# A change to a kernel

A Trainium2 kernel in Tile for eight cores. Each change is traced through the code before it is run; then its result is given, and at the end why.

## The inputs

From the reference program:

~~~python
kernel_name = 'mk_flamingo_gated_d1_seqx_r8_c1f298'
~~~

The reference program's inputs, by name, type and shape, before any split over the cores:

~~~text
x: bfloat16 [32, 64, 256]
ctx_2048: bfloat16 [32, 64, 256]
g_xattn: bfloat16 [1]
g_ffn: bfloat16 [1]
L0_xattn_Wq: bfloat16 [256, 256]
L0_xattn_bq: bfloat16 [256]
L0_xattn_Wkv: bfloat16 [256, 512]
L0_xattn_bkv: bfloat16 [512]
L0_xattn_Wp: bfloat16 [256, 256]
L0_xattn_bp: bfloat16 [256]
L0_ffn_router_weight: bfloat16 [8, 256]
L0_ffn_gate_up_proj: bfloat16 [8, 352, 256]
L0_ffn_down_proj: bfloat16 [8, 256, 176]
L0_ffn_sh_gate_w: bfloat16 [704, 256]
L0_ffn_sh_up_w: bfloat16 [704, 256]
L0_ffn_sh_down_w: bfloat16 [256, 704]
L0_ffn_shared_gate_w: bfloat16 [1, 256]
~~~

## The kernel

This version passes the check below.

~~~python
import numpy as np
import concourse.bass as bass
from concourse import mybir
from concourse.kernels.custom_comms.mesh import tile_mesh_allgather_device, tile_mesh_alltoall_device
AF = mybir.ActivationFunctionType
ALU = mybir.AluOpType
AX = mybir.AxisListType
ENG = mybir.EngineType
F32 = mybir.dt.float32
F16 = mybir.dt.float16
BF = mybir.dt.bfloat16
GROUPS = [list(range(8))]
CORE = ("core_a", "core_b", "hbm")
MAGIC = 12582912.0
NT = 16
LEAD = 7
def input_shard_spec():
    return {
        "L0_xattn_Wq": (None, CORE),
        "L0_xattn_bq": (CORE,),
    }
def kernel(tc, ins, outs):
    nc = tc.nc
    x = ins["x"][:, :, :].rearrange("b s d -> (b s) d")
    ctx = ins["ctx_2048"][:, :, :].rearrange("b s d -> (b s) d")
    out = outs[0][:, :, :].rearrange("b s d -> (b s) d")
    Wq, bq = ins["L0_xattn_Wq"], ins["L0_xattn_bq"]
    Wkv, bkv = ins["L0_xattn_Wkv"], ins["L0_xattn_bkv"]
    Wp, bp = ins["L0_xattn_Wp"], ins["L0_xattn_bp"]
    rw, gup, dwn = ins["L0_ffn_router_weight"], ins["L0_ffn_gate_up_proj"], ins["L0_ffn_down_proj"]
    sg, su, sd = ins["L0_ffn_sh_gate_w"], ins["L0_ffn_sh_up_w"], ins["L0_ffn_sh_down_w"]
    sgw = ins["L0_ffn_shared_gate_w"]
    pid = nc.partition_id()
    cst_np = np.zeros((128, 257), np.float32)
    cst_np[:, 0:128] = np.eye(128)
    for h in range(2):
        for d in range(16):
            cst_np[h * 16 + d, 128 + h * 32 + d] = 1.0
    cst_np[64:, 256] = 255.0
    cst_d = nc.inline_tensor(cst_np, name="cst_c")
    dd = nc.dram_tensor("down_cols", [256, 2176], BF)
    with (
        tc.sbuf_pool(name="const", bufs=1) as cp,
        tc.sbuf_pool(name="work", bufs=2) as wp,
        tc.sbuf_pool(name="epool", bufs=11) as ep,
        tc.psum_pool(name="ps1", bufs=2) as ps1,
        tc.psum_pool(name="ps2", bufs=3) as ps2,
        tc.psum_pool(name="ps3", bufs=1) as ps3,
    ):
        ctxT = cp.tile([128, 2, 2048], BF, name="ctxT")
        xT = cp.tile([128, 2, 2048], BF, name="xT")
        sqT = cp.tile([128, 2, 2048], BF, name="sqT")
        wkv = cp.tile([128, 2, 64], BF, name="wkv")
        bkv_s = cp.tile([128, 64], BF, name="bkv_s")
        wq = cp.tile([128, 2, 32], BF, name="wq")
        cst = cp.tile([128, 257], F32, name="cst")
        bqb = cp.tile([128, 32], BF, name="bqb")
        gts = cp.tile([128, 2], BF, name="gts")
        bpb = cp.tile([128, 256], BF, name="bpb")
        wps = cp.tile([128, 2, 256], BF, name="wps")
        rws = cp.tile([9, 256], BF, name="rws")
        xown = cp.tile([128, 2, 256], BF, name="xown")
        wgT = cp.tile([128, 2, 2112], BF, name="wgT")
        wuT = cp.tile([128, 2, 2112], BF, name="wuT")
        dT = cp.tile([128, 17, 256], BF, name="dT")
        ident = cst[:, 0:128]
        nc.vector.memset(bkv_s[:], 0.0)
        def tr(eng, dst, src, r0, r1):
            eng.dma_start_transpose(out=dst[:, :, r0:r1], in_=src[r0:r1, :])
        tbl = cp.tile([1, 1], F32, name="tbl")
        nc.vector.memset(tbl[:], 0.0)
        xh = cp.tile([128, 2, 256], BF, name="xh")
        tr(nc.sync, ctxT, ctx, 0, 512)
        with nc.allow_non_contiguous_dma(reason="column slices of the kv weights"):
            for p in range(2):
                nc.scalar.dma_start(
                    out=wkv[:, :, p * 32 : p * 32 + 32],
                    in_=Wkv[:, bass.ds(pid * 32 + p * 256, 32)].rearrange("(k p) n -> p k n", p=128),
                )
            nc.scalar.dma_start(
                out=bkv_s[0:1, :],
                in_=bkv[:].rearrange("(p n) -> p n", p=2)[:, bass.ds(pid * 32, 32)].unsqueeze(0),
            )
        nc.scalar.activation(tbl[:], tbl[:], AF.Sqrt)
        nc.gpsimd.dma_start(out=wq[:], in_=Wq[:, :].rearrange("(k p) n -> p k n", p=128))
        nc.gpsimd.dma_start(out=xh[:], in_=x[0:256, :].rearrange("(t p) d -> p t d", p=128))
        nc.gpsimd.dma_start(out=cst[:], in_=cst_d[:, :])
        nc.gpsimd.dma_start(out=bqb[:], in_=bq[:].partition_broadcast(128))
        tr(nc.sync, xT, x, 0, 256)
        tr(nc.sync, ctxT, ctx, 512, 1024)
        tr(nc.sync, ctxT, ctx, 1024, 1536)
        tr(nc.sync, ctxT, ctx, 1536, 2048)
        tr(nc.sync, xT, x, 256, 1024)
        tr(nc.sync, xT, x, 1024, 2048)
        nc.sync.dma_start(out=gts[:, 0:1], in_=ins["g_xattn"][:].partition_broadcast(128))
        nc.sync.dma_start(out=gts[:, 1:2], in_=ins["g_ffn"][:].partition_broadcast(128))
        nc.sync.dma_start(out=rws[0:8, :], in_=rw[:, :])
        nc.sync.dma_start(out=rws[8:9, :], in_=sgw[:, :])
        nc.sync.dma_start(out=bpb[:], in_=bp[:].partition_broadcast(128))
        nc.sync.dma_start(out=wps[:], in_=Wp[:, :].rearrange("(k p) n -> p k n", p=128))
        for g in range(2):
            nc.sync.dma_start(out=xown[:, g, :], in_=x[bass.ds(pid * 128 + g * 1024, 128), :])
        nc.sync.dma_start(
            out=dd[:, 0:1408].rearrange("h (e i) -> h e i", e=8), in_=dwn[:, :, :].rearrange("e h i -> h e i")
        )
        nc.sync.dma_start(out=dd[:, 1408:2112], in_=sd[:, :])
        nc.sync.dma_start(out=dd[:, 2112:2176], in_=sd[:, 0:64])
        for e in range(8):
            nc.sync.dma_start_transpose(out=wgT[:, :, e * 176 : (e + 1) * 176], in_=gup[e, 0:176, :])
            nc.sync.dma_start_transpose(out=wuT[:, :, e * 176 : (e + 1) * 176], in_=gup[e, 176:352, :])
        nc.sync.dma_start_transpose(out=wgT[:, :, 1408:2112], in_=sg[:, :])
        nc.sync.dma_start_transpose(out=wuT[:, :, 1408:2112], in_=su[:, :])
        nc.sync.dma_start_transpose(out=dT[:], in_=dd[:, :])
        zer = cp.tile([128, 512], BF, name="zer")
        nc.vector.memset(zer[:], 0.0)
        sel0 = cp.tile([128, 128], BF, name="sel0")
        nc.vector.memset(sel0[:], 0.0)
        nc.vector.memset(sel0[0:1, :], 1.0)
        ones32 = cp.tile([32, 128], F32, name="ones32")
        nc.vector.memset(ones32[:], 1.0)
        o256 = cp.tile([128, 128], BF, name="o256")
        nc.vector.memset(o256[:], 1.0 / 256.0)
        k1024 = cp.tile([128, 1], F16, name="k1024")
        nc.vector.memset(k1024[:], 1024.0)
        one16 = cp.tile([128, 1], BF, name="one16")
        nc.vector.memset(one16[:], 1.0 / 256.0)
        mhalf = cp.tile([128, NT], F32, name="mhalf")
        nc.vector.memset(mhalf[:], -0.5)
        Kn = cp.tile([128, NT, 2, 64], BF, name="Kn")
        Qn = cp.tile([128, NT, 2, 64], BF, name="Qn")
        nc.gpsimd.memset(Kn[:, :, :, 50:64], 0.0)
        nc.gpsimd.memset(Kn[:, :, :, 48:50], 1.0)
        nc.gpsimd.memset(Qn[:, :, :, 48:64], 0.0)
        Vst = cp.tile([128, NT, 128], F16, name="Vst")
        nc.gpsimd.memset(Vst[:, :, 64:128], 1.0)
        for h in range(2):
            nc.gpsimd.memset(Vst[:, :, h * 32 + 16 : h * 32 + 32], 0.0)
        identb = cp.tile([128, 128], BF, name="identb")
        bq4 = cp.tile([128, 32], F32, name="bq4")
        wc = cp.tile([128, 2, 32], F32, name="wc")
        wch = cp.tile([128, 2, 2, 33], BF, name="wch")
        cms = cp.tile([128, 32], F32, name="cms")
        nc.vector.memset(wch[:, 0, :, 32:33], 1.0 / 256.0)
        nc.vector.memset(wch[:, 1, :, 32:33], 0.0)
        KT = cp.tile([128, 2048], BF, name="KT")
        ks = cp.tile([128, NT, 64], F32, name="ks")
        rs = cp.tile([128, NT], F32, name="rs")
        qs = cp.tile([128, NT, 34], F32, name="qs")
        QT1 = cp.tile([128, 2048], BF, name="QT1")
        QT2 = cp.tile([128, 2048], BF, name="QT2")
        svc = cp.tile([128, 2], F32, name="svc")
        vof = cp.tile([128, 1], F32, name="vof")
        tg = cp.tile([128, 2], F32, name="tg")
        rwT = cp.tile([128, 2, 9], F32, name="rwT")
        osend = [cp.tile([128, 8, 18], F32, name=f"osend{g}") for g in range(2)]
        orecv = [cp.tile([128, 8, 18], F32, name=f"orecv{g}") for g in range(2)]
        def quant(src, dst, n, order, name, te):
            sh = [128, n, 2, 16]
            lo_at, hi2_at = (16, 32) if order == "k" else (32, 16)
            am, sc, ri = (cp.tile([128, n, 2], F32, name=f"{v}{name}") for v in ("am", "sc", "ri"))
            qi, qh = (cp.tile(sh, F32, name=f"{v}{name}") for v in ("qi", "qh"))
            nc.vector.tensor_reduce(am[:], src, AX.X, ALU.max, apply_absolute_value=True)
            yield
            nc.vector.tensor_scalar(sc[:], am[:], 1.0 / 127.0, 1e-8, ALU.mult, ALU.max)
            yield
            nc.vector.reciprocal(ri[:], sc[:])
            yield
            te.tensor_tensor(qi[:], src, ri[:].unsqueeze(3).to_broadcast(sh), ALU.mult)
            yield
            nc.vector.tensor_scalar(qi[:], qi[:], MAGIC, MAGIC + 127.0, ALU.add, ALU.min)
            yield
            nc.vector.tensor_scalar(qi[:], qi[:], MAGIC - 127.0, MAGIC, ALU.max, ALU.subtract)
            yield
            hi = dst[:, :, :, 0:16]
            scb = sc[:].unsqueeze(3).to_broadcast(sh)
            if te is nc.vector:
                nc.vector.tensor_tensor(hi, qi[:], scb, ALU.mult)
            te.tensor_tensor(qh[:], qi[:], scb, ALU.mult)
            yield
            if te is not nc.vector:
                nc.scalar.copy(hi, qh[:])
                yield
            te.tensor_tensor(dst[:, :, :, lo_at : lo_at + 16], qh[:], hi, ALU.subtract)
            nc.scalar.copy(dst[:, :, :, hi2_at : hi2_at + 16], hi)
            yield
        def run(*gens, steps=None):
            gens = list(gens)
            n = 0
            while gens and (steps is None or n < steps):
                for g in list(gens):
                    try:
                        next(g)
                    except StopIteration:
                        gens.remove(g)
                n += 1
        V = {}
        def k_proj(q):
            pool, tag = (ps1, "s1") if q < 2 else (ps2, "s2")
            kv = pool.tile([128, 4, 64], F32, tag=tag, name="kvp")
            for j in range(4):
                t = q * 4 + j
                for k in range(2):
                    nc.tensor.matmul(
                        kv[:, j, :], ctxT[:, k, t * 128 : (t + 1) * 128], wkv[:, k, :], start=(k == 0), stop=False
                    )
                nc.tensor.matmul(kv[:, j, :], sel0[:], bkv_s[:], start=False, stop=True)
            nc.scalar.copy(ks[:, q * 4 : q * 4 + 4, :], kv[:])
        def k_quant(q):
            src = ks[:, q * 4 : q * 4 + 4, 0:32].rearrange("p t (h d) -> p t h d", h=2)
            return quant(src, Kn[:, q * 4 : q * 4 + 4, :, :], 4, "k", f"k{q}", nc.vector)
        def k_trans(q):
            tp = ps2.tile([128, 512], BF, tag="s2", name="ktp")
            for j in range(4):
                nc.tensor.transpose(
                    tp[:, j * 128 : (j + 1) * 128], Kn[:, q * 4 + j, :, :].rearrange("p h c -> p (h c)"), identb[:]
                )
            nc.scalar.copy(KT[:, q * 512 : (q + 1) * 512], tp[:])
        def squares(t0, n):
            c = slice(t0 * 128, (t0 + n) * 128)
            if t0 == 2:
                nc.gpsimd.tensor_tensor(sqT[:, :, c], xT[:, :, c], xT[:, :, c], ALU.mult)
            else:
                nc.scalar.activation(sqT[:, :, c], xT[:, :, c], AF.Square)
        def q_proj(t0, n):
            qp = ps2.tile([128, n, 34], F32, tag="s2", name="qp")
            for j in range(n):
                c = slice((t0 + j) * 128, (t0 + j + 1) * 128)
                for k in range(2):
                    for s in range(2):
                        nc.tensor.matmul(
                            qp[:, j, 0:33],
                            xT[:, k, c],
                            wch[:, s, k, :],
                            start=(k == 0 and s == 0),
                            stop=(k == 1 and s == 1),
                        )
            for j in range(n):
                c = slice((t0 + j) * 128, (t0 + j + 1) * 128)
                for k in range(2):
                    nc.tensor.matmul(qp[:, j, 33:34], sqT[:, k, c], one16[:], start=(k == 0), stop=(k == 1))
            nc.scalar.copy(qs[:, t0 : t0 + n, :], qp[:])
        def q_norm(t0, n):
            te = nc.gpsimd
            sl = slice(t0, t0 + n)
            m2 = cp.tile([128, n], F32, name=f"m2{t0}")
            v = cp.tile([128, n], F32, name=f"v{t0}")
            mean = qs[:, sl, 32]
            te.tensor_tensor(m2[:], mean, mean, ALU.mult)
            te.tensor_tensor(v[:], qs[:, sl, 33], m2[:], ALU.subtract)
            te.tensor_scalar(v[:], v[:], 0.0, 1e-5, ALU.max, ALU.add)
            nc.scalar.activation(m2[:], v[:], AF.Sqrt)
            yield
            nc.vector.reciprocal(rs[:, sl], m2[:])
            q = cp.tile([128, n, 32], F32, name=f"qn{t0}")
            te.tensor_tensor(q[:], qs[:, sl, 0:32], rs[:, sl].unsqueeze(2).to_broadcast([128, n, 32]), ALU.mult)
            te.tensor_tensor(q[:], q[:], bq4[:].unsqueeze(1).to_broadcast([128, n, 32]), ALU.add)
            yield
            src = q[:].rearrange("p t (h d) -> p t h d", h=2)
            yield from quant(src, Qn[:, sl, :, :], n, "q", f"q{t0}", te)
        def q_stats():
            st = cp.tile([128, 2, 6], F32, name="qst")
            mv = cp.tile([128, 2, 2], F32, name="qmv")
            nc.vector.bn_stats(st[:, 0, :], xh[:, 0, :])
            yield
            nc.vector.bn_stats(st[:, 1, :], xh[:, 1, :])
            yield
            for j in range(2):
                nc.vector.bn_aggr(mv[:, j, :], st[:, j, :])
            yield
            ve = cp.tile([128, 2], F32, name="qve")
            nc.vector.tensor_scalar(ve[:], mv[:, :, 1], 1e-5, None, ALU.add)
            nc.gpsimd.tensor_tensor(rs[:, 0:2], ve[:], mhalf[:, 0:2], ALU.pow)
            yield
        def q_weights(cm):
            nc.vector.tensor_copy(cms[:], cm[:])
            yield
            nc.vector.tensor_tensor(wc[:], wq[:], cms[:].unsqueeze(1).to_broadcast([128, 2, 32]), ALU.subtract)
            yield
            nc.vector.tensor_scalar(wc[:], wc[:], 0.25, None, ALU.mult)
            yield
            nc.vector.tensor_copy(wch[:, 0, :, 0:32], wc[:])
            yield
            nc.vector.tensor_tensor(wch[:, 1, :, 0:32], wc[:], wch[:, 0, :, 0:32], ALU.subtract)
            yield
        def q_first():
            qp = ps2.tile([128, 2, 32], F32, tag="s2", name="qp0")
            for j in range(2):
                c = slice(j * 128, (j + 1) * 128)
                for k in range(2):
                    for w in range(2):
                        nc.tensor.matmul(
                            qp[:, j, :],
                            xT[:, k, c],
                            wch[:, w, k, 0:32],
                            start=(k == 0 and w == 0),
                            stop=(k == 1 and w == 1),
                        )
            q = cp.tile([128, 2, 32], F32, name="qn0")
            V["q0"] = (qp, q)
        def q_first_quant():
            qp, q = V["q0"]
            for j in range(2):
                nc.vector.scalar_tensor_tensor(q[:, j, :], qp[:, j, :], rs[:, j : j + 1], bq4[:], ALU.mult, ALU.add)
            yield
            src = q[:].rearrange("p t (h d) -> p t h d", h=2)
            yield from quant(src, Qn[:, 0:2, :, :], 2, "q", "q0", nc.vector)
        def q_trans(t0, n):
            tp = ps2.tile([128, n * 128], BF, tag="s2", name="qtp")
            for j in range(n):
                nc.tensor.transpose(
                    tp[:, j * 128 : (j + 1) * 128], Qn[:, t0 + j, :, :].rearrange("p h c -> p (h c)"), identb[:]
                )
            nc.scalar.copy(QT1[:, t0 * 128 : (t0 + n) * 128], tp[:])
        def v_scale(part):
            if part == 0:
                V["vam"] = vam = cp.tile([128, 32], F32, name="vam")
                nc.vector.tensor_reduce(
                    vam[:], ks[:, :, 32:64].rearrange("p t c -> p c t"), AX.X, ALU.max, apply_absolute_value=True
                )
                return
            vam = V["vam"]
            vp = ps3.tile([128, 512], F32, tag="acc", name="vp")
            nc.tensor.transpose(vp[0:32, 0:128], vam[:], ident)
            V["vp"] = vp
        def v_bcast(part):
            if part == 1:
                vp2 = ps3.tile([128, 512], F32, tag="acc", name="vp2")
                nc.tensor.matmul(vp2[:, 0:32], ones32[:], V["dg"][:], start=True, stop=True)
                nc.tensor.matmul(vp2[:, 32:33], cst[0:32, 128:256], V["sv"][:], start=True, stop=True)
                V["rvb"] = rvb = cp.tile([128, 33], F32, name="rvb")
                nc.scalar.copy(rvb[:], vp2[:, 0:33])
                return
            V["sv"] = sv = cp.tile([32, 1], F32, name="sv")
            nc.vector.tensor_reduce(sv[:], V["vp"][0:32, 0:128], AX.X, ALU.max)
            nc.vector.tensor_scalar(sv[:], sv[:], 1.0 / 127.0, 1e-8, ALU.mult, ALU.max)
            rv = cp.tile([32, 1], F32, name="rv")
            nc.vector.reciprocal(rv[:], sv[:])
            dg = cp.tile([32, 32], F32, name="dg")
            nc.vector.tensor_scalar(dg[:], cst[0:32, 0:32], rv[:], None, ALU.mult)
            V["dg"] = dg
        def v_scaled():
            rvb = V["rvb"]
            vq = cp.tile([128, NT, 32], F32, name="vq")
            nc.gpsimd.tensor_tensor(
                vq[:], ks[:, :, 32:64], rvb[:, 0:32].unsqueeze(1).to_broadcast([128, NT, 32]), ALU.mult
            )
            nc.gpsimd.tensor_tensor(svc[:, 0:1], rvb[:, 32:33], cst[:, 256:257], ALU.add)
            nc.gpsimd.tensor_scalar(svc[:, 1:2], rvb[:, 32:33], -1.0, 0.0, ALU.mult, ALU.add)
            V["vq"] = vq
        def v_round():
            vq = V["vq"]
            nc.vector.tensor_scalar(vq[:], vq[:], MAGIC, MAGIC + 127.0, ALU.add, ALU.min)
            for h in range(2):
                nc.vector.tensor_scalar(
                    Vst[:, :, h * 32 : h * 32 + 16],
                    vq[:, :, h * 16 : h * 16 + 16],
                    MAGIC - 127.0,
                    MAGIC,
                    ALU.max,
                    ALU.subtract,
                )
        def v_sum():
            vsp = ps3.tile([128, 512], F32, tag="acc", name="vsp")
            for t in range(NT):
                nc.tensor.matmul(vsp[:, 0:1], Vst[:, t, :], k1024[:], start=(t == 0), stop=(t == NT - 1))
            nc.scalar.activation(vof[:], vsp[:, 0:1], AF.Identity, scale=svc[:, 1:2])
        mp, nm, Et, Rt, acc, accs = {}, {}, {}, {}, {}, {}
        S1 = {}
        def scores(i):
            t, kc = i // 4, i % 4
            S1[i] = s = ps1.tile([128, 2, 512], F32, tag="s1", name="s1")
            for h in range(2):
                nc.tensor.matmul(
                    s[:, h, :],
                    QT1[64 * h : 64 * h + 64, t * 128 : (t + 1) * 128],
                    KT[64 * h : 64 * h + 64, kc * 512 : (kc + 1) * 512],
                    start=True,
                    stop=True,
                )
        def row_max(i):
            t, kc = i // 4, i % 4
            if kc == 0:
                mp[t] = wp.tile([128, 4, 2], F32, name="mp")
            nc.vector.tensor_reduce(mp[t][:, kc, :], S1[i][:], AX.X, ALU.max)
            if kc == 3:
                nm[t] = wp.tile([128, 2], F32, name="nm")
                nc.vector.tensor_reduce(nm[t][:], mp[t][:].rearrange("p k h -> p h k"), AX.X, ALU.max, negate=True)
        def neg_max(t):
            nc.gpsimd.tensor_copy(Qn[:, t, :, 48:49], nm[t][:].unsqueeze(2))
            nc.gpsimd.tensor_tensor(Qn[:, t, :, 49:50], nm[t][:].unsqueeze(2), Qn[:, t, :, 48:49], ALU.subtract)
        def q2_trans(t):
            tp = ps3.tile([128, 128], BF, tag="acc", name="q2p")
            nc.tensor.transpose(tp[:], Qn[:, t, :, :].rearrange("p h c -> p (h c)"), identb[:])
            nc.scalar.copy(QT2[:, t * 128 : (t + 1) * 128], tp[:])
        def scores_t(j):
            tj, kj = j // 4, j % 4
            Et[j] = ep.tile([128, 2, 4, 128], F16, name="E")
            s2 = [ps2.tile([128, 4, 128], F32, tag="s2", name="s2") for _ in range(2)]
            for a in range(4):
                kt = kj * 4 + a
                for h in range(2):
                    nc.tensor.matmul(
                        s2[h][:, a, :],
                        KT[64 * h : 64 * h + 64, kt * 128 : (kt + 1) * 128],
                        QT2[64 * h : 64 * h + 64, tj * 128 : (tj + 1) * 128],
                        start=True,
                        stop=True,
                    )
            for h in range(2):
                nc.scalar.activation(Et[j][:, h, :, :], s2[h][:], AF.Exp)
            Rt[j] = ep.tile([128, 2, 4, 128], F16, name="R")
            eng = nc.vector if j >= 57 else nc.gpsimd
            eng.tensor_scalar(
                Rt[j][:].rearrange("p h a q -> p (h a q)"),
                Et[j][:].rearrange("p h a q -> p (h a q)"),
                255.0,
                1024.0,
                ALU.mult,
                ALU.add,
            )
        def values(js):
            for j in js:
                tj, kj = j // 4, j % 4
                if kj == 0:
                    acc[tj] = ps3.tile([128, 128], F32, tag="acc", name="acc")
                for a in range(4):
                    kt = kj * 4 + a
                    for m in range(4):
                        src = (Rt if m < 2 else Et)[j][:, m % 2, a, :]
                        nc.tensor.matmul(
                            acc[tj][32 * m : 32 * m + 32, :],
                            Vst[:, kt, 32 * m : 32 * m + 32],
                            src,
                            start=(kt == 0),
                            stop=(kt == NT - 1),
                            skip_group_check=True,
                        )
        def drain(t):
            accs[t] = wp.tile([128, 128], F32, name="accs")
            nc.scalar.activation(accs[t][:], acc[t][:], AF.Identity, bias=vof[:], scale=svc[:, 0:1])
        def out_trans(t):
            pool, tag = (ps3, "acc") if t < 13 else (ps2, "s2")
            op = pool.tile([128, 128], F32, tag=tag, name="op")
            nc.tensor.transpose(op[:], accs[t][:], ident)
            accs[t] = op
        def out_send(t):
            op4 = accs[t][:].rearrange("p (g c) -> p g c", c=32)
            o = osend[t // 8]
            nc.scalar.copy(o[:, t % 8, 0:16].bitcast(BF).rearrange("p (h d) -> p h d", h=2), op4[:, 0:2, 0:16])
            nc.scalar.copy(o[:, t % 8, 16:18], op4[:, 2:4, 0])
        def exchange(g):
            tile_mesh_alltoall_device(tc, orecv[g][:], osend[g][:], replica_groups=GROUPS)
        F = [{}, {}]
        def f_bias(g):
            F[g]["xb"] = xb = cp.tile([128, 256], F32, name=f"xb{g}")
            nc.vector.scalar_tensor_tensor(xb[:], bpb[:], tg[:, 0:1], xown[:, g, :], ALU.mult, ALU.add)
        def f_onorm(g):
            rz = wp.tile([128, 8, 2], F32, name="rz")
            F[g]["on"] = on = wp.tile([128, 8, 32], BF, name="on")
            nc.vector.reciprocal(rz[:], orecv[g][:, :, 16:18])
            nc.vector.tensor_tensor(
                on[:].rearrange("p r (h d) -> p r h d", h=2),
                orecv[g][:, :, 0:16].bitcast(BF).rearrange("p r (h d) -> p r h d", h=2),
                rz[:].unsqueeze(3).to_broadcast([128, 8, 2, 16]),
                ALU.mult,
            )
        def f_proj(g):
            on = F[g]["on"]
            tp = ps1.tile([128, 2, 128], BF, tag="s1", name="otp")
            for k in range(2):
                nc.tensor.transpose(
                    tp[:, k, :], on[:].rearrange("p r c -> p (r c)")[:, k * 128 : (k + 1) * 128], identb[:]
                )
            oT = wp.tile([128, 2, 128], BF, name="oT")
            nc.vector.tensor_copy(oT[:], tp[:])
            F[g]["oT"] = oT
        def f_resid(g):
            oT = F[g]["oT"]
            y = ps1.tile([128, 256], F32, tag="s1", name="y")
            for k in range(2):
                nc.tensor.matmul(y[:], oT[:, k, :], wps[:, k, :], start=(k == 0), stop=(k == 1))
            F[g]["x1"] = x1 = cp.tile([128, 256], F32, name=f"x1{g}")
            nc.vector.scalar_tensor_tensor(x1[:], y[:], tg[:, 0:1], F[g]["xb"][:], ALU.mult, ALU.add)
            st2 = wp.tile([128, 6], F32, name="st2")
            F[g]["mv2"] = mv2 = wp.tile([128, 2], F32, name="mv2")
            nc.vector.bn_stats(st2[:], x1[:])
            nc.vector.bn_aggr(mv2[:], st2[:])
            ve = wp.tile([128, 1], F32, name="ve")
            nc.vector.tensor_scalar(ve[:], mv2[:, 1:2], 1e-5, None, ALU.add)
            F[g]["rstd"] = rstd = wp.tile([128, 1], F32, name="rstd")
            nc.gpsimd.tensor_tensor(rstd[:], ve[:], mhalf[:, 0:1], ALU.pow)
        def f_norm(g):
            xc = wp.tile([128, 256], F32, name="xc")
            nc.vector.tensor_scalar(xc[:], F[g]["x1"][:], F[g]["mv2"][:, 0:1], F[g]["rstd"][:], ALU.subtract, ALU.mult)
            xp = ps1.tile([128, 2, 128], F32, tag="s1", name="xp")
            for k in range(2):
                nc.tensor.transpose(xp[:, k, :], xc[:, k * 128 : (k + 1) * 128], ident)
            F[g]["xnT"] = xnT = cp.tile([128, 2, 128], BF, name=f"xnT{g}")
            F[g]["xf"] = xf = wp.tile([128, 2, 128], F32, name="xf")
            nc.scalar.copy(xnT[:], xp[:])
            nc.vector.tensor_copy(xf[:], xp[:])
        def f_route(g):
            xf = F[g]["xf"]
            lg = ps1.tile([128, 9], F32, tag="s1", name="lg")
            for k in range(2):
                nc.tensor.matmul(lg[:], xf[:, k, :], rwT[:, k, :], start=(k == 0), stop=(k == 1))
            F[g]["ls"] = ls = wp.tile([128, 9], F32, name="ls")
            nc.vector.tensor_copy(ls[:], lg[:])
            F[g]["m8"] = m8 = wp.tile([128, 8], F32, name="m8")
            nc.vector.max(m8[:], ls[:, 0:8])
            td2 = wp.tile([128, 2], F32, name="td2")
            nc.vector.tensor_tensor(td2[:, 0:1], m8[:, 0:1], m8[:, 1:2], ALU.subtract)
            nc.vector.tensor_copy(td2[:, 1:2], ls[:, 8:9])
            F[g]["th"] = th = wp.tile([128, 2], F32, name="th")
            nc.scalar.activation(th[:], td2[:], AF.Tanh, scale=0.5)
        def f_combine(g):
            ls, m8, th = F[g]["ls"], F[g]["m8"], F[g]["th"]
            u2 = wp.tile([128, 1], F32, name="u2")
            nc.vector.tensor_scalar(u2[:], th[:, 0:1], -0.5, 0.5, ALU.mult, ALU.add)
            F[g]["cb"] = cb = cp.tile([128, 9], F32, name=f"cb{g}")
            c2 = wp.tile([128, 8], F32, name="c2")
            nc.vector.tensor_scalar(cb[:, 0:8], ls[:, 0:8], m8[:, 1:2], u2[:], ALU.is_ge, ALU.mult)
            nc.vector.tensor_scalar(c2[:], ls[:, 0:8], m8[:, 0:1], th[:, 0:1], ALU.is_ge, ALU.mult)
            nc.vector.tensor_tensor(cb[:, 0:8], cb[:, 0:8], c2[:], ALU.add)
            nc.vector.tensor_scalar(cb[:, 8:9], th[:, 1:2], 0.5, 0.5, ALU.mult, ALU.add)
        def f_gates(g, b):
            G = ps1.tile([128, 2, 512], F32, tag="s1", name="G")
            for u, w in ((0, wgT), (1, wuT)):
                for k in range(2):
                    nc.tensor.matmul(
                        G[:, u, 0:352],
                        F[g]["xnT"][:, k, :],
                        w[:, k, b * 352 : (b + 1) * 352],
                        start=(k == 0),
                        stop=(k == 1),
                    )
            F[g]["G", b] = G
        def f_act(g, b):
            if b == 0:
                F[g]["hN"] = cp.tile([128, 2176], BF, name=f"hN{g}")
                F[g]["hT"] = cp.tile([128, 17, 128], BF, name=f"hT{g}")
            G, hN, cb = F[g]["G", b], F[g]["hN"], F[g]["cb"]
            sl = wp.tile([128, 352], BF, name="sl")
            nc.scalar.activation(sl[:], G[:, 0, 0:352], AF.Silu)
            for q in range(2) if b < 4 else (0,):
                e, w = (2 * b + q, 176) if b < 4 else (8, 352)
                nc.vector.scalar_tensor_tensor(
                    hN[:, b * 352 + q * 176 : b * 352 + q * 176 + w],
                    sl[:, q * 176 : q * 176 + w],
                    cb[:, e : e + 1],
                    G[:, 1, q * 176 : q * 176 + w],
                    ALU.mult,
                    ALU.mult,
                )
        CH = [(0, 2), (2, 3), (5, 3), (8, 3), (11, 2), (13, 3), (16, 1)]
        def f_htrans(g, n):
            c0, m = CH[n]
            pr = 128 if c0 < 16 else 64
            tp = ps2.tile([128, 4, 128], BF, tag="s2", name="htp")
            for c in range(m):
                nc.tensor.transpose(tp[0:pr, c, :], F[g]["hN"][:, (c0 + c) * 128 : (c0 + c) * 128 + pr], identb[:])
            nc.scalar.copy(F[g]["hT"][0:pr, c0 : c0 + m, :], tp[0:pr, 0:m, :])
        def f_down(g, n):
            c0, m = CH[n]
            pr = 128 if c0 < 16 else 64
            if n == 0:
                F[g]["z"] = ps3.tile([128, 256], F32, tag="acc", name="z")
            for c in range(c0, c0 + m):
                nc.tensor.matmul(
                    F[g]["z"][:], F[g]["hT"][0:pr, c, :], dT[0:pr, c, :], start=(c == 0), stop=(c == 16)
                )
        def f_experts(g):
            f_gates(g, 0)
            for b in range(9):
                if b < 6:
                    f_act(g, b)
                    if b + 1 < 6:
                        f_gates(g, b + 1)
                if 1 <= b < 8:
                    f_htrans(g, b - 1) if b < 6 else None
                if b == 6:
                    f_htrans(g, 5)
                    f_htrans(g, 6)
                if 2 <= b:
                    f_down(g, b - 2)
        def f_store(g):
            fo = cp.tile([128, 256], BF, name=f"fo{g}")
            nc.vector.scalar_tensor_tensor(fo[:], F[g]["z"][:], tg[:, 1:2], F[g]["x1"][:], ALU.mult, ALU.add)
            fa = cp.tile([128, 8, 256], BF, name=f"fa{g}")
            tile_mesh_allgather_device(tc, fa[:], fo[:], "R p f -> S p R f", replica_groups=GROUPS)
            nc.sync.dma_start(
                out=out[g * 1024 : (g + 1) * 1024, :].rearrange("(r p) d -> p r d", p=128), in_=fa[:]
            )
        with tc.manual_schedule(engines={ENG.PE, ENG.Activation, ENG.DVE, ENG.Pool}):
            wz = ps2.tile([128, 512], F32, tag="s2", name="wz")
            for _ in range(8):
                nc.tensor.matmul(wz[:], zer[:, 0:128], zer[:], start=True, stop=True)
            cm = ps3.tile([128, 32], F32, tag="acc", name="cm")
            for k in range(2):
                nc.tensor.matmul(cm[:], o256[:], wq[:, k, :], start=(k == 0), stop=(k == 1))
            run(q_weights(cm), q_stats())
            nc.gpsimd.tensor_copy(identb[:], ident)
            nc.vector.tensor_scalar(bq4[:], bqb[:], 0.25, None, ALU.mult)
            kq = [k_quant(q) for q in range(4)]
            k_proj(0)
            q_first()
            k_proj(1)
            k_proj(2)
            qq0 = q_first_quant()
            run(kq[0], steps=2)
            run(kq[0], qq0)
            k_trans(0)
            q_trans(0, 2)
            k_proj(3)
            scores(0)
            squares(2, 6)
            run(kq[1], kq[2])
            k_trans(1)
            scores(1)
            k_trans(2)
            q_proj(2, 6)
            row_max(0)
            run(kq[3], steps=5)
            qq1 = q_norm(2, 6)
            run(qq1, steps=1)
            row_max(1)
            scores(2)
            run(kq[3])
            k_trans(3)
            squares(8, 8)
            run(qq1, steps=1)
            row_max(2)
            scores(3)
            run(qq1, steps=4)
            q_proj(8, 8)
            qq2 = q_norm(8, 8)
            run(qq2, steps=1)
            row_max(3)
            pv_at = {4 * t + 15: t for t in range(14)}
            pv_at.update({69: 14, 72: 15})
            drain_at = {4 * t + 16: t for t in range(14)}
            drain_at.update({70: 14, 73: 15})
            op_at = {4 * t + 17: t for t in range(14)}
            op_at.update({71: 14, 73: 15})
            for i in range(4, 74):
                if i in drain_at:
                    drain(drain_at[i])
                if i == 8:
                    q_trans(2, 6)
                if i < 64:
                    scores(i)
                if i >= 4 and i % 4 == 0 and (i - 4) // 4 < NT:
                    neg_max((i - 4) // 4)
                if i in pv_at:
                    t = pv_at[i]
                    values(range(4 * t, 4 * t + 4))
                if i in op_at:
                    out_trans(op_at[i])
                    out_send(op_at[i])
                    if op_at[i] % 8 == 7:
                        exchange(op_at[i] // 8)
                if i < 64:
                    row_max(i)
                if i >= 6 and i % 4 == 2 and (i - 6) // 4 < NT:
                    q2_trans((i - 6) // 4)
                if i == 4:
                    run(qq1, steps=3)
                    run(qq2, steps=1)
                if i == 5:
                    run(qq1)
                    v_scale(0)
                    nc.scalar.activation(tg[:], gts[:], AF.Tanh)
                if i == 7:
                    v_scale(1)
                    run(qq2, steps=4)
                    v_bcast(0)
                if i == 9:
                    run(qq2, steps=3)
                    v_bcast(1)
                    v_scaled()
                if i == 11:
                    run(qq2)
                    v_round()
                if i == 13:
                    v_sum()
                if i == 24:
                    q_trans(8, 8)
                if i == 28:
                    rp = ps2.tile([128, 2, 16], BF, tag="s2", name="rp")
                    for k in range(2):
                        nc.tensor.transpose(rp[:, k, 0:9], rws[:, k * 128 : (k + 1) * 128], identb[0:9, 0:9])
                    nc.vector.tensor_copy(rwT[:], rp[:, :, 0:9])
                if 0 <= i - LEAD < 64:
                    scores_t(i - LEAD)
                if i == 62:
                    f_onorm(0)
                if i == 64:
                    f_bias(0)
                    f_proj(0)
                if i == 65:
                    f_resid(0)
                if i == 66:
                    f_norm(0)
                if i == 67:
                    f_route(0)
                if i == 68:
                    f_combine(0)
                    f_bias(1)
            f_experts(0)
            f_store(0)
            f_onorm(1)
            f_proj(1)
            f_resid(1)
            f_norm(1)
            f_route(1)
            f_combine(1)
            f_experts(1)
            f_store(1)
~~~

## The check

Each version is built for the chip and then run in the instruction-level simulator with its race detector on. The run must end, and the outputs must be finite and agree with the reference within bounds. A version can fail by a data race, a semaphore race, a deadlock, NaN or inf, wrong values, a read of memory that it has not written, or a refusal by the build. The simulator fills memory that was never written with NaN and refuses most reads of bytes that still belong to an earlier tile. Tile gives a tile its slot at its first write; tiles of one tag take their slots in the order in which the code first writes them, while other ready work may be reordered; a deadlock over slots is found when the kernel is built.

## Change 1, to the kernel above

~~~diff
--- before.py
+++ after.py
@@ -437,17 +437,21 @@
                         )
         def drain(t):
             accs[t] = wp.tile([128, 128], F32, name="accs")
-            nc.scalar.activation(accs[t][:], acc[t][:], AF.Identity, bias=vof[:], scale=svc[:, 0:1])
+            if t < 13:
+                nc.scalar.activation(accs[t][:], acc[t][:], AF.Identity, bias=vof[:], scale=svc[:, 0:1])
+            else:
+                nc.vector.tensor_scalar(accs[t][:], acc[t][:], svc[:, 0:1], vof[:], ALU.mult, ALU.add)
         def out_trans(t):
-            pool, tag = (ps3, "acc") if t < 13 else (ps2, "s2")
+            pool, tag = (ps3, "acc") if t < 12 else (ps2, "s2")
             op = pool.tile([128, 128], F32, tag=tag, name="op")
             nc.tensor.transpose(op[:], accs[t][:], ident)
             accs[t] = op
         def out_send(t):
             op4 = accs[t][:].rearrange("p (g c) -> p g c", c=32)
             o = osend[t // 8]
-            nc.scalar.copy(o[:, t % 8, 0:16].bitcast(BF).rearrange("p (h d) -> p h d", h=2), op4[:, 0:2, 0:16])
-            nc.scalar.copy(o[:, t % 8, 16:18], op4[:, 2:4, 0])
+            copy = nc.scalar.copy if t < 12 else nc.vector.tensor_copy
+            copy(o[:, t % 8, 0:16].bitcast(BF).rearrange("p (h d) -> p h d", h=2), op4[:, 0:2, 0:16])
+            copy(o[:, t % 8, 16:18], op4[:, 2:4, 0])
         def exchange(g):
             tile_mesh_alltoall_device(tc, orecv[g][:], osend[g][:], replica_groups=GROUPS)
         F = [{}, {}]
@@ -636,33 +640,23 @@
             qq2 = q_norm(8, 8)
             run(qq2, steps=1)
             row_max(3)
-            pv_at = {4 * t + 15: t for t in range(14)}
-            pv_at.update({69: 14, 72: 15})
-            drain_at = {4 * t + 16: t for t in range(14)}
-            drain_at.update({70: 14, 73: 15})
-            op_at = {4 * t + 17: t for t in range(14)}
-            op_at.update({71: 14, 73: 15})
-            for i in range(4, 74):
-                if i in drain_at:
-                    drain(drain_at[i])
+            pv_at, drain_at, op_at = {}, {}, {}
+            for t in range(NT):
+                p = {13: 66, 14: 68, 15: 70}.get(t, 4 * t + 15)
+                pv_at[p] = [4 * t, 4 * t + 1]
+                pv_at[p + 1] = [4 * t + 2, 4 * t + 3]
+                drain_at[p + 1] = t
+                op_at[{13: 68, 14: 70, 15: 71}.get(t, p + 3)] = t
+            q2_at = {4 * t + 5: t for t in range(NT)}
+            for i in range(4, 72):
                 if i == 8:
                     q_trans(2, 6)
                 if i < 64:
                     scores(i)
                 if i >= 4 and i % 4 == 0 and (i - 4) // 4 < NT:
                     neg_max((i - 4) // 4)
-                if i in pv_at:
-                    t = pv_at[i]
-                    values(range(4 * t, 4 * t + 4))
-                if i in op_at:
-                    out_trans(op_at[i])
-                    out_send(op_at[i])
-                    if op_at[i] % 8 == 7:
-                        exchange(op_at[i] // 8)
                 if i < 64:
                     row_max(i)
-                if i >= 6 and i % 4 == 2 and (i - 6) // 4 < NT:
-                    q2_trans((i - 6) // 4)
                 if i == 4:
                     run(qq1, steps=3)
                     run(qq2, steps=1)
@@ -692,20 +686,29 @@
                     nc.vector.tensor_copy(rwT[:], rp[:, :, 0:9])
                 if 0 <= i - LEAD < 64:
                     scores_t(i - LEAD)
+                if i in pv_at:
+                    values(pv_at[i])
+                if i in drain_at:
+                    drain(drain_at[i])
+                if i in q2_at:
+                    q2_trans(q2_at[i])
+                if i in op_at:
+                    out_trans(op_at[i])
+                    out_send(op_at[i])
+                    if op_at[i] % 8 == 7:
+                        exchange(op_at[i] // 8)
                 if i == 62:
                     f_onorm(0)
-                if i == 64:
                     f_bias(0)
+                    f_bias(1)
+                if i == 65:
                     f_proj(0)
-                if i == 65:
+                if i == 67:
                     f_resid(0)
-                if i == 66:
+                if i == 70:
                     f_norm(0)
-                if i == 67:
-                    f_route(0)
-                if i == 68:
-                    f_combine(0)
-                    f_bias(1)
+            f_route(0)
+            f_combine(0)
             f_experts(0)
             f_store(0)
             f_onorm(1)
~~~

### Trace

1. The diff, hunk by hunk.
- `drain`: ACT `activation` for t < 13, DVE `tensor_scalar` otherwise. It touches `acc[t]` (ps3 "acc", one slot), `accs` (two slots), `svc` and `vof`.
- `out_trans`: `op` moves to ps2 "s2" from t = 12 instead of 13.
- `out_send`: DVE `tensor_copy` from t = 12, into `osend[1]`.
- Timetables: `values` is split into pairs of j on trips p and p+1, with new `drain_at`, `op_at` and `q2_at`. The loop ends at 71.
- In-trip order: values, drain, q2 and op now follow `scores_t`.
- Tail: `f_bias(0)` and `f_bias(1)` at 62, `f_proj(0)` at 65, `f_resid(0)` at 67, `f_norm(0)` at 70. `f_route(0)` and `f_combine(0)` follow the loop.

2. New operands. `nc.vector.tensor_scalar(accs[t][:], acc[t][:], svc[:, 0:1], vof[:], ALU.mult, ALU.add)` has one PSUM tensor input, two [128,1] F32 pointer scalars and an F32 SBUF output. The Trainium skill's scalar-operand page asks that two pointer scalars share a dtype, and both are F32. The value is acc*svc + vof, which is what Identity with scale and bias gives. One extra fp32 rounding of the product is of the size of the rounding already in `vof`. Legal, and numerically equivalent at this scale.

3. `copy(o[:, t % 8, 0:16].bitcast(BF)...)` on DVE. Sixteen F32 words are 32 bf16 elements, split 2x16, and the source `op4[:, 0:2, 0:16]` is 2x16 F32 in PSUM. The destination is SBUF, so the narrow-write rule of PSUM does not apply. The second copy is [128,2] from columns 64 and 96 into words 16:18. Shapes agree.

4. Timetable by hand.
- t=0: values at 15 (j 0,1) and 16 (j 2,3), drain 16, op 18.
- t=7: 43, 44, drain 44, op 46, then `exchange(0)`.
- t=12: 63, 64, drain 64, op 66.
- t=13: 66, 67, drain 67, op 68.
- t=14: 68, 69, drain 69, op 70.
- t=15: 70, 71, drain 71, op 71, then `exchange(1)`.

No dictionary key is used twice, and range(4, 72) reaches 71. All sixteen tiles are summed, drained and sent.

5. Is every E and R tile written before `values`? `scores_t(j)` runs on trip j+7. Trip 15 reads j 0,1 (written on 7 and 8). Trip 66 reads 52,53. Trip 70 reads 60,61, and trip 71 reads 62,63, the latter written on 70. Reads follow writes throughout.

6. Do the 11 slots of E and R suffice? On trip 4t+15, `scores_t(4t+8)` comes before the pair 4t,4t+1 is read, so 9 tiles are live (4t to 4t+8). On the next trip 4t+2 to 4t+9 gives 8. In the tail, trip 66 holds 52 to 59, which is 8. Nine at most against eleven, so no wait points forward.

7. The single "acc" slot: does another tile land between the two halves of `acc[t]`? In the steady state, trips mod 4 go: 3 first half, 0 second half and drain, 1 q2p and its copy, 2 op and its copies. Then the next acc comes at 3. For t=11: acc 59 and 60, q2p(14) at 61, op(11) at 62. Then acc(12) takes 63 and 64, and q2p(15) is at 65.
Trip 66 starts acc(13), and op(12) is written on the same trip between its halves. Had op(12) used ps3, PE would wait for a drain behind itself. The line `if t < 12 else (ps2, "s2")` sends it to s2. op(13) on 68 falls inside acc(14), and op(14) on 70 inside acc(15); both are in s2 too.

8. The early users of "acc" in the loop. q2p(0) is on trip 5, `vp` on 7 with its DVE read in `v_bcast(0)` on the same trip. `vp2` on 9 is copied to `rvb` before q2p(1) later on 9. `vsp` on 13 is read by the `vof` activation before q2p(2) on 13. acc(0) comes on 15. Every release stands earlier in code order than the next first write, so the in-order queues have no cycle here.

9. Does the earlier q2 read finished data? `neg_max(t)` is on 4t+4 and `q2_trans(t)` on 4t+5. `nm[0]` comes from `row_max(3)` before the loop. For t=2 on 13, Qn's quantisation by `run(qq1)` finished on 5. For t=15, `row_max(63)`, `neg_max(15)` on 64, q2 on 65, and `scores_t(60)` on 67. For a middle tile, t=8: neg_max 36 and q2 37, after `q_trans(8,8)` on 24 read zeros at columns 48:50. The order holds.

10. Split accumulation. `start=(kt == 0)` occurs once per m, each m in its own 32-partition quadrant of the bank. The Trainium skill's PSUM page says first_mm clears bits per bank and quadrant. PE work between the halves (`scores`, `scores_t`, `q_trans(8, 8)` on 24, `rp` on 28, `f_norm(0)` on 70, op from 12 on) goes to other banks, as separate pools. The second pair has kj 2,3, so it allocates nothing and keeps adding until kt = 15.

11. s2 slots in the tail. Trip 66 writes two s2 tiles (59) and op(12). Its predecessors were read by exps issued earlier. op(12) is freed by DVE copies that need only the transpose, itself needing drain(12) on ACT at 64. DVE work before it needs E from exps already issued (`R` for 57 to 59) or the transposes into otp, earlier in code (`oT`). Trips 70 and 71 place op(14) after `scores_t(63)`, then op(15). All releases precede.

12. `accs` has two slots: drain(12) 64, read 66; drain(13) 67, read 68; drain(14) 69, read 70; drain(15) 71, read 71. No slot is retaken before its transpose in order.

13. Tail stages. `f_onorm(0)` at 62 follows `exchange(0)` at 46. `f_bias` reads `bpb`, `tg` (trip 5) and `xown`, into separate tiles. otp 65, y 67, xp 70 and lg after the loop use s1 slots last read by `row_max` 62 and 63 and by the copies of their own stages. `f_norm` reads `mv2` and `rstd` from 67. `f_route` reads `xf` from 70, and `cb` exists before `f_experts(0)`.

14. `exchange(1)` now precedes `f_route(0)`. Its `osend[1]` rows come from ACT (t 8 to 11) and DVE (12 to 15), all earlier in code. The helper's body is not printed. `f_route(0)` supplies nothing to the exchange, and every core runs the same order. `z` takes the acc slot after drain(15) on DVE. Dependencies on DVE instead of ACT are tracked by tile access, PSUM banks included.

15. Forecast. No fault was met. The riskiest new access is op(12) between the halves of acc(13) on trip 66, and `(ps3, "acc") if t < 12 else (ps2, "s2")` closes it. A small remainder of doubt lies in the unprinted exchange helper. The version should run to the end with right values.

Verdict before the run: it passes the check (chance of passing: 90 in 100).

### Result

The version passed the check.

## Why change 1 passed

A near version deadlocked:

~~~text
concourse.bass_interp.DeadlockException: Deadlock detected!
Tile op_2890 (needed by I-2891, InstMatmult from kernel.py::447) is waiting for a slot of tag 'acc' of pool 'ps3' (bufs=1); all of that tag's slots are held by acc_2857.
If the tiles on a line above must be live at the same time, raise bufs= for their tag or give some of them another tag.
Core 0, ins I-2892, InstTensorCopy from kernel.py::453 deadlocked waiting for instruction I-2891, InstMatmult from kernel.py::447 to complete in instruction I-2892
Core 0, ins I-2893, InstTensorCopy from kernel.py::454 deadlocked waiting for instruction I-2891, InstMatmult from kernel.py::447 to complete in instruction I-2893
[cut]
~~~

From that version to this one:

~~~diff
--- before.py
+++ after.py
@@ -443,5 +443,5 @@
                 nc.vector.tensor_scalar(accs[t][:], acc[t][:], svc[:, 0:1], vof[:], ALU.mult, ALU.add)
         def out_trans(t):
-            pool, tag = (ps3, "acc") if t < 13 else (ps2, "s2")
+            pool, tag = (ps3, "acc") if t < 12 else (ps2, "s2")
             op = pool.tile([128, 128], F32, tag=tag, name="op")
             nc.tensor.transpose(op[:], accs[t][:], ident)
@@ -450,5 +450,5 @@
             op4 = accs[t][:].rearrange("p (g c) -> p g c", c=32)
             o = osend[t // 8]
-            copy = nc.scalar.copy if t < 13 else nc.vector.tensor_copy
+            copy = nc.scalar.copy if t < 12 else nc.vector.tensor_copy
             copy(o[:, t % 8, 0:16].bitcast(BF).rearrange("p (h d) -> p h d", h=2), op4[:, 0:2, 0:16])
             copy(o[:, t % 8, 16:18], op4[:, 2:4, 0])
~~~

The tightest place is the single "acc" slot of `ps3` once the tail packs the sums closer. In the steady state, `op` for tile t comes on trip 4t+18, after `acc[t]` is drained on 4t+16 and before `acc[t+1]` starts on 4t+19. From t = 12 this fails: `op_at` gives trip 66 for op(12), and on that trip `values([52, 53])` has already started `acc[13]`. That tile is released by `drain(13)` on trip 67, after `values([54, 55])`. PE takes its work in written order under `manual_schedule`. A transpose waiting for the slot would stand ahead of the matmuls that lead to its release. The line `pool, tag = (ps3, "acc") if t < 12 else (ps2, "s2")` moves op(12) to another tag. It also covers op(13) on 68 and op(14) on 70.

The near version has `t < 13` there. Its message says that `op_2890` waits for tag 'acc' with `bufs=1`, held by `acc_2857`: likely op(12) and `acc[13]`. The copies I-2892 and I-2893 in `out_send` wait only for the transpose I-2891. The deciding rule comes from the code and the message: one slot, and a release behind the waiter on an in-order engine.

The trace in hindsight. The forecast was right. Step 7 decided it: it placed `acc[13]` on trips 66 and 67 with op(12) between the halves, named the threshold 12 as what closes it, and foresaw that ps3 would stall PE, which is what the near version's message reports. The recount agrees: nine live E and R tiles at most against eleven slots, drains on 64, 67, 69 and 71, ops on 66, 68, 70 and 71. Step 14 rested partly on the unprinted body of the exchange helper; the pass settles that doubt for the simulator, as it does the slot orders of steps 8, 11 and 12. Behaviour on a chip was not run.

To carry over. When an accumulation into a tag with one slot is split across loop trips and its timetable is compressed, list every tile of that tag trip by trip, tail included, and check that none is first written between the halves on the same in-order engine.
